# A change to a kernel

A Trainium2 kernel in raw Bass. Each change is traced through the code before it is run; then its result is given, and at the end why.

## The inputs

From the reference program:

~~~python
kernel_name = 'mk_vit_tower_d1_tok_img1024_r4_61b719'
~~~

The reference program's inputs, by name, type and shape:

~~~text
x: float32 [64, 3, 96, 96]
L0_tok_ln1_g: float32 [768]
L0_tok_ln1_b: float32 [768]
L0_tok_W_proj: float32 [768, 256]
L0_tok_b_proj: float32 [256]
L0_tok_ln2_g: float32 [256]
L0_tok_ln2_b: float32 [256]
L0_tok_cls_token: float32 [1, 1, 256]
L0_tok_pos_emb: float32 [1, 37, 256]
L0_attn_Wq: float32 [256, 256]
L0_attn_bq: float32 [256]
L0_attn_Wk: float32 [256, 256]
L0_attn_bk: float32 [256]
L0_attn_Wv: float32 [256, 256]
L0_attn_bv: float32 [256]
L0_attn_Wo: float32 [256, 256]
L0_attn_bo: float32 [256]
L0_ffn_rhs: float32 [256, 256]
~~~

## The kernel

This version passes the check below.

~~~python
from contextlib import ExitStack
import concourse.bass as bass
from concourse import mybir
ALU = mybir.AluOpType
ACT = mybir.ActivationFunctionType
AX = mybir.AxisListType
F32 = mybir.dt.float32
BF16 = mybir.dt.bfloat16
I32 = mybir.dt.int32
P = 128
EPS = 1e-5
INT8_MAX = 127.0
AMAX_FLOOR = 1e-12
ROUND = 12582912.0
RSQRT_SEED = 0x5F3759DF
MASKED = -1e30
def vit_block(nc, x, ln1_g, ln1_b, W_proj, b_proj, ln2_g, ln2_b, cls_token, pos_emb,
              Wq, bq, Wk, bk, Wv, bv, Wo, bo, rhs, c_ident, c_decay, c_even, out):
    B, C, H, W = x.shape
    PS = 16
    NH_, NW = H // PS, W // PS
    NP = NH_ * NW
    T = NP + 1
    D = Wq.shape[0]
    PD = C * PS * PS
    HD = 16
    HEADS = D // HD
    KC = PD // P
    DC = D // P
    HPC = P // (2 * HD)
    HP = HEADS // 2
    VW = 2 * HD + 2
    G = 16
    NG = B // G
    SR = G * NH_
    STRIP = PS * W
    NT_ = G * NP
    TILES = -(-NT_ // P)
    CLS = NT_
    TOK = NT_ + 1
    ROWS = [min(P, TOK - P * t) for t in range(TILES)]
    PROWS = [min(P, NT_ - P * t) for t in range(TILES)]
    CROW = ROWS[-1] - 1
    IB = 2
    NB = G // IB
    JP = 64
    AR = 64 + NP
    SW = DC * 2
    HALF = NT_ // 2
    NX = 2 * KC
    NQK = 4 * DC
    O_BANK, RING, NRING = 4, 5, 3
    O_COL = 512 - HP * VW
    PARTS = ((0, 3), (3, TILES))
    ST = 3
    assert D == 256 and T <= JP and NP <= 64 and NG * G == B and CROW % 32 == 0
    with ExitStack() as ctx:
        def sb(name, shape, dt=F32):
            return ctx.enter_context(nc.sbuf_tensor(name, shape, dt))
        def sem(name):
            return ctx.enter_context(nc.semaphore(name))
        ps = ctx.enter_context(nc.psum_tensor("ps", [P, 8, 512], F32))
        ident = sb("ident", [P, P])
        identb = sb("identb", [P, P], BF16)
        decay = sb("decay", [P, T])
        decayb = sb("decayb", [P, T], BF16)
        even = sb("even", [P, 2])
        wraw = sb("wraw", [P, KC, D])
        wg = sb("wg", [P, KC, D])
        g1 = sb("g1", [P, KC])
        b1 = sb("b1", [P, KC])
        raw4 = sb("raw4", [P, 5, DC, D])
        wT = sb("wT", [P, 4, DC, D])
        rT = sb("rT", [P, DC, D])
        rq = sb("rq", [P, DC, D], BF16)
        rqT = sb("rqT", [P, DC, D], BF16)
        bqc = sb("bqc", [P, DC])
        bkc = sb("bkc", [P, DC])
        bkm = sb("bkm", [P, 2, DC])
        bvc = sb("bvc", [P, DC])
        yb = sb("yb", [P, D])
        g2 = sb("g2", [P, D])
        b2 = sb("b2", [P, D])
        pos = sb("pos", [P, TILES, D])
        ob = sb("ob", [P, D])
        rsc = sb("rsc", [P, 3, DC])
        rsb = sb("rsb", [P, D])
        dg = sb("dg", [P, DC, P])
        ones = sb("ones", [P, P])
        rep = sb("rep", [P, AR], BF16)
        xs = sb("xs", [SR, C, STRIP])
        xn = sb("xn", [SR, NW, KC, P])
        xT = sb("xT", [P, KC, NT_])
        y = sb("y", [P, TILES, D])
        h = sb("h", [P, TILES, D])
        hb = sb("hb", [P, TILES, D])
        hn = sb("hn", [P, TILES, D])
        hT = sb("hT", [P, DC, TOK])
        vs = sb("vs", [P, 2, TILES, HP, VW])
        V = sb("V", [P, G, HP, VW])
        Q = sb("Q", [P, DC, NT_])
        KK = sb("KK", [P, DC, G, 2, T])
        mx = sb("mx", [P, HPC * SW])
        pr_ = sb("probs", [P, HPC * SW, JP])
        pT = sb("pT", [P, DC, HPC, AR])
        den = sb("den", [P, HEADS])
        on = sb("on", [P, D])
        oT = sb("oT", [P, DC, TOK])
        after = raw4[:].rearrange("p i c d -> p (i c) d")
        h2 = after[:, 0:TILES, :]
        zq = after[:, TILES:2 * TILES, :]
        zb = sb("zb", [P, TILES, D], BF16)
        qT = sb("qT", [P, TILES, DC, P], BF16)
        fo = zq
        res = sb("res", [P, TILES, D])
        st1 = sb("st1", [P, NW, 2, 6])
        st2, st3, st4 = (sb(f"st{i}", [P, TILES, 2, 3]) for i in (2, 3, 4))
        mv1 = sb("mv1", [P, NW, 2])
        rn = {i: sb(f"rn{i}", [P, 2, NW]) for i in range(1, 5)}
        nw = sb("nw", [P, 3, NW])
        tick = sb("tick", [1, 1])
        cm = sb("cm", [P, 2, TILES])
        lsc = sb("lsc", [P, 3, TILES])
        vscr = nc.dram_tensor("vscr", (2, TOK, HP * VW), F32, kind="Internal").ap()
        s_ident = sem("s_ident")
        s_wp = sem("s_wp")
        s_const = sem("s_const")
        s_wT = sem("s_wT")
        s_ready = sem("s_ready")
        s_setup_pe = sem("s_setup_pe")
        s_rq = sem("s_rq")
        s_wg = sem("s_wg")
        s_pos = sem("s_pos")
        s_setup_pool = sem("s_setup_pool")
        s_chain = sem("s_chain")
        s_x = sem("s_x")
        s_ln = [None] + [sem(f"s_ln{i}") for i in range(1, 5)]
        s_xn = sem("s_xn")
        s_xt = sem("s_xt")
        s_xe = sem("s_xe")
        s_xa = sem("s_xa")
        s_pj = sem("s_pj")
        s_y = sem("s_y")
        s_z = sem("s_z")
        s_m = sem("s_m")
        s_h = sem("s_h")
        s_hb = sem("s_hb")
        s_hn = sem("s_hn")
        s_ht = sem("s_ht")
        s_he = sem("s_he")
        s_v = sem("s_v")
        s_ve = sem("s_ve")
        s_vst = sem("s_vst")
        s_vld = sem("s_vld")
        s_qk = sem("s_qk")
        s_qe = sem("s_qe")
        s_ke = sem("s_ke")
        s_s = sem("s_s")
        s_sub = sem("s_sub")
        s_exp = sem("s_exp")
        s_pt = sem("s_pt")
        s_pe = [sem("s_pe0"), sem("s_pe1")]
        s_pv = sem("s_pv")
        s_on = sem("s_on")
        s_ot = sem("s_ot")
        s_oe = sem("s_oe")
        s_c0 = sem("s_c0")
        s_c0e = sem("s_c0e")
        s_wo = sem("s_wo")
        s_h2 = sem("s_h2")
        s_zq = sem("s_zq")
        s_zb = sem("s_zb")
        s_qt = sem("s_qt")
        s_qte = sem("s_qte")
        s_ff = sem("s_ff")
        s_fo = sem("s_fo")
        s_res = sem("s_res")
        s_out = sem("s_out")
        block = ctx.enter_context(nc.Block())
        def out_pieces():
            for t in range(TILES):
                r = 0
                while r < PROWS[t]:
                    i, n = divmod(P * t + r, NP)
                    k = min(NP - n, PROWS[t] - r)
                    yield t, r, i, n, k
                    r += k
        PIECES = list(out_pieces())
        NOUT = len(PIECES) + 1
        def units(kind, *idx):
            return [(kind, i) for i in idx]
        T5 = range(TILES)
        GAPS = [(units("wo", *T5), units("st", 0, 1) + units("qk", 4), units("st", 2, 3) + units("qk", 5)),
                (units("ln1", 0) + units("qk", 6, 7) + units("xn", 0, 1, 2),
                 units("xt", 0, 1) + units("xn", 3) + units("xt", 2),
                 units("xn", 4) + units("xt", 3) + units("xn", 5) + units("xt", 4, 5)),
                (units("xt", 6, 7, 8, 9), units("xt", 10, 11) + units("ln4", 0), units("pj", 0)),
                (units("zq", *T5) + units("pj", 1), units("am", 0, 1), units("pj", 2) + units("am", 2, 3, 4)),
                (units("ln2", 0) + units("z", 0, 1, 2) + units("pj", 3), units("rd", 0), units("pj", 4)),
                (units("ln2", 1) + units("z", 3, 4) + units("qt", 0, 1) + units("ff", 0, 1, 2) + units("qt", 2)
                 + units("ff", 3, 4), units("ln3", 0) + units("hn", 0, 1, 2), []),
                (units("ht", 0, 1, 2) + units("vv", 0, 1), units("ln3", 1) + units("hn", 3, 4) + units("vv", 2),
                 units("qk", 0)),
                (units("qk", 1, 2) + units("ht", 3, 4), units("vv", 3), units("vv", 4) + units("qk", 3))]
        FRONT = [u for u in units("st", 0, 1, 2, 3) + units("ln1", 0) + units("xn", *range(NW)) + units("wg", 0)
                 + units("xt", *range(NX)) + units("pj", 0, 1, 2) + units("pos", 0) + units("ln2", 0)
                 + units("z", 0, 1, 2) + units("pj", 3, 4) + units("ln2", 1) + units("z", 3, 4)
                 + units("weights", 0) + units("ln3", 0) + units("hn", 0, 1, 2) + units("ht", 0, 1, 2)
                 + units("vv", 0, 1, 2) + units("ln3", 1) + units("hn", 3, 4) + units("qk", 0, 1, 2, 3)
                 + units("ht", 3, 4) + units("vv", 3, 4) + units("c0", 0)]
        BACK = units("wo", *T5) + units("ln4", 0) + units("zq", *T5) + units("am", *T5) + units("rd", 0) \
            + units("qt", 0, 1, 2) + units("ff", *T5)
        RING_KINDS = ("wo", "qk", "xt", "pj", "qt", "ff", "ht", "vv", "c0")
        BACK_KINDS = ("wo", "ln4", "zq", "am", "rd", "qt", "ff")
        assert len(GAPS) == NB and TILES == 5 and ST * 4 == 2 * NW
        def late(u):
            return u[0] == "qk" and u[1] >= NQK // 2
        def group_of(u, g):
            return g if late(u) else g - 1 if u[0] in BACK_KINDS else g + 1
        class Segment:
            def __init__(self, gaps, back, front, before):
                def runs(u):
                    return late(u) or (back if u[0] in BACK_KINDS else front)
                self.gaps = [[[u for u in part if runs(u)] for part in gap] for gap in gaps]
                order = [u for gap in self.gaps for part in gap for u in part if u[0] in RING_KINDS]
                ring = before.ring if before else []
                assert len(ring) >= NRING or not before
                self.bank, self.prev = {}, {}
                start = before.next_bank if before else 0
                prior = [(u, -1) for u in ring[-NRING:]]
                line = prior + [(u, 0) for u in order]
                for n, u in enumerate(order):
                    self.bank[u] = RING + (start + n) % NRING
                    self.prev[u] = line[n + len(prior) - NRING] if n + len(prior) >= NRING else None
                self.ring, self.next_bank = order or ring, (start + len(order)) % NRING
        PROLOGUE = Segment([(FRONT, [])], False, True, None)
        FIRST = Segment(GAPS, False, True, PROLOGUE)
        SLOT = Segment(GAPS, True, True, FIRST)
        assert SLOT.next_bank == FIRST.next_bank and SLOT.ring[-NRING:] == FIRST.ring[-NRING:]
        LAST = Segment(GAPS, True, False, SLOT)
        EPILOGUE = Segment([(BACK, [])], True, False, LAST)
        def bcast_rows(vec, n):
            return vec.rearrange("(a d) -> a d", a=1).partition_broadcast(n).rearrange("p a d -> p (a d)")
        IDENT_LOADS = [(ident[:], c_ident), (decay[0:NP, :], c_decay), (even[:], c_even)]
        WP_LOADS = []
        for c in range(C):
            for half in range(2):
                WP_LOADS.append((wraw[:, 2 * c + half, :], W_proj[half * P * C:(half + 1) * P * C, :]
                                 .rearrange("(p c) e -> p c e", c=C)[:, c, :]))
            WP_LOADS.append((g1[:, 2 * c:2 * c + 2], ln1_g.rearrange("(h p c) -> p h c", h=2, c=C)[:, :, c]))
            WP_LOADS.append((b1[:, 2 * c:2 * c + 2], ln1_b.rearrange("(h p c) -> p h c", h=2, c=C)[:, :, c]))
        WP_LOADS.append((yb[:], bcast_rows(b_proj, P)))
        CONST_LOADS = [(g2[:], bcast_rows(ln2_g, P)), (b2[:], bcast_rows(ln2_b, P)), (ob[:], bcast_rows(bo, P)),
                       (h[CROW:CROW + 1, TILES - 1, :], cls_token[0, :, :]),
                       (hb[CROW:CROW + 1, TILES - 1, :], pos_emb[0, 0:1, :])]
        for t, r, i, k0, k in PIECES:
            CONST_LOADS.append((pos[r:r + k, t, :], pos_emb[0, 1 + k0:1 + k0 + k, :]))
        for i, w in enumerate((Wq, Wk, Wv, Wo, rhs)):
            CONST_LOADS.append((raw4[:, i, :, :], w.rearrange("(c p) d -> p c d", p=P)))
        for dst, b in ((bqc, bq), (bkc, bk), (bvc, bv)):
            CONST_LOADS.append((dst[:], b.rearrange("(c p) -> p c", p=P)))
        def after(eng, semaphore, count):
            if not isinstance(count, int) or count > 0:
                eng.wait_ge(semaphore, count)
        def slots(eng, slot):
            slot(0, FIRST)
            with eng.Fori(1, NG - 1) as g:
                slot(g, SLOT)
            slot(NG - 1, LAST)
        CHAIN = 163
        def pt_evac(eng, g, b, c):
            eng.wait_ge(s_pt, g * (NB * DC) + b * DC + c + 1)
            src = ps[:, c, :].rearrange("p (n r) -> p n r", n=HPC)[:, :, 0:AR]
            if c:
                ins = eng.activation(pT[:, c, :, :], src, ACT.Copy)
            else:
                ins = eng.tensor_copy(pT[:, c, :, :], src)
            ins.then_inc(s_pe[c], 1)
        def xt_evac(eng, f, i, bank):
            eng.wait_ge(s_xt, f * NX + i + 1)
            j, k = divmod(i, KC)
            dst = xT[:, k, :].rearrange("p (s j u) -> p j u s", j=2, u=3)[:, j]
            src = ps[:, bank, 0:3 * SR].rearrange("p (u s) -> p u s", u=3)
            if i % 2:
                eng.activation(dst, src, ACT.Copy).then_inc(s_xa, 1)
            else:
                eng.tensor_copy(dst, src).then_inc(s_xe, 1)
        @block.sync
        def _(sp):
            for dst, src in IDENT_LOADS:
                sp.dma_start(dst, src).then_inc(s_ident, 16)
            for dst, src in WP_LOADS:
                sp.dma_start(dst, src, allow_slow_non_contiguous=True).then_inc(s_wp, 16)
            for dst, src in CONST_LOADS:
                sp.dma_start(dst, src, allow_slow_non_contiguous=True).then_inc(s_const, 16)
            def values(f):
                after(sp, s_vld, f * 64)
                sp.wait_ge(s_ve, f * (2 * TILES) + 2 * TILES)
                full = P * (TILES - 1)
                for e in range(2):
                    sp.dma_start(vscr[e, 0:full, :].rearrange("(t p) n -> p t n", p=P),
                                 vs[:, e, 0:TILES - 1, :, :].rearrange("p t a b -> p t (a b)")).then_inc(s_vst, 16)
                    sp.dma_start(vscr[e, full:TOK, :],
                                 vs[0:ROWS[-1], e, TILES - 1, :, :].rearrange("p a b -> p (a b)")).then_inc(s_vst, 16)
            def results(g):
                for t in range(TILES):
                    sp.wait_ge(s_res, g * TILES + t + 1)
                    for tt, r, i, k0, k in PIECES:
                        if tt == t:
                            sp.dma_start(out[bass.ds(g * G + i, 1), 1 + k0:1 + k0 + k, :].rearrange("a n d -> (a n) d"),
                                         res[r:r + k, t, :]).then_inc(s_out, 16)
                sp.dma_start(out[bass.ds(g * G, G), 0:1, :].rearrange("i a d -> a i d"),
                             res[CROW:CROW + 1, TILES - 1, :].unsqueeze(1).to_broadcast([1, G, D])
                             ).then_inc(s_out, 16)
            def slot(g, seg):
                if seg is not FIRST:
                    results(g - 1)
                if seg is not LAST:
                    values(g + 1)
            values(0)
            slots(sp, slot)
            results(NG - 1)
            sp.wait_ge(s_out, NG * NOUT * 16)
        @block.gpsimd
        def _(pool):
            def load_x(f):
                after(pool, s_xn, f * NW)
                for c in range(C):
                    src = x[bass.ds(f * G, G), c].rearrange("b (h r) w -> b h (r w)", h=NH_)
                    pool.dma_start(xs[:, c, :], src).then_inc(s_x, 16)
            def tokens(f):
                for t in T5:
                    r = PROWS[t]
                    pool.wait_ge(s_z, f * TILES + t + 1)
                    pool.tensor_tensor(y[0:r, t, :], y[0:r, t, :], g2[0:r, :], ALU.mult).then_inc(s_m, 1)
                    pool.wait_ge(s_m, f * TILES + t + 1)
                    pool.tensor_tensor(h[0:r, t, :], y[0:r, t, :], pos[0:r, t, :], ALU.add).then_inc(s_h, 1)
            def residual(g):
                after(pool, s_h2, g * TILES)
                pool.wait_ge(s_h, g * TILES + TILES)
                for t in T5:
                    r = ROWS[t]
                    pool.tensor_tensor(hb[0:r, t, :], h[0:r, t, :], ob[0:r, :], ALU.add).then_inc(s_hb, 1)
            def results(g):
                for t in T5:
                    r = ROWS[t]
                    pool.wait_ge(s_fo, g * TILES + t + 1)
                    after(pool, s_out, g * (NOUT * 16))
                    pool.tensor_tensor(res[0:r, t, :], fo[0:r, t, :], h2[0:r, t, :], ALU.add).then_inc(s_res, 1)
            def slot(g, seg):
                if seg is not LAST:
                    load_x(g + 1)
                residual(g)
                if seg is not LAST:
                    tokens(g + 1)
                if seg is not FIRST:
                    results(g - 1)
            load_x(0)
            pool.memset(V[:], 0.0).then_inc(s_setup_pool, 1)
            pool.memset(vs[:], 0.0).then_inc(s_setup_pool, 1)
            pool.memset(pr_[:], 0.0).then_inc(s_setup_pool, 1)
            pool.wait_ge(s_setup_pool, 3)
            pool.memset(vs[:, 0, :, :, 2 * HD:2 * HD + 1], 1.0).then_inc(s_setup_pool, 1)
            pool.memset(vs[:, 1, :, :, 2 * HD + 1:VW], 1.0).then_inc(s_setup_pool, 1)
            pool.wait_ge(s_pos, 1)
            tokens(0)
            pool.wait_ge(s_ready, 1)
            slots(pool, slot)
            results(NG - 1)
        @block.scalar
        def _(act):
            def normalise(dst, src, n, r, t):
                return act.activation(dst[0:r, t, :], src[0:r, t, :], ACT.Identity, bias=rn[n][0:r, 1, t:t + 1],
                                      scale=rn[n][0:r, 0, t:t + 1])
            def part_ready(f, n, t):
                for p, (lo, _) in enumerate(PARTS):
                    if t == lo:
                        act.wait_ge(s_ln[n], f * len(PARTS) + p + 1)
            def unit(g, u, seg):
                kind, i = u
                bank, f = seg.bank.get(u), group_of(u, g)
                if kind == "xn":
                    if i == 0:
                        act.wait_ge(s_ln[1], f + 1)
                        after(act, s_xt, f * NX)
                    src = xs[:, :, :].rearrange("p c (r w q) -> p w c r q", w=NW, q=PS)[:, i]
                    act.activation(xn[:, i, :, :].rearrange("p (c h) (r q) -> p c (h r) q", c=C, q=PS), src,
                                   ACT.Identity, bias=rn[1][0:SR, 1, i:i + 1],
                                   scale=rn[1][0:SR, 0, i:i + 1]).then_inc(s_xn, 1)
                elif kind == "z":
                    part_ready(f, 2, i)
                    normalise(y, y, 2, PROWS[i], i).then_inc(s_z, 1)
                elif kind == "hn":
                    part_ready(f, 3, i)
                    if i == 0:
                        after(act, s_ht, f * TILES)
                    normalise(hn, h, 3, ROWS[i], i).then_inc(s_hn, 1)
                elif kind == "zq":
                    if i == 0:
                        act.wait_ge(s_ln[4], f + 1)
                    normalise(zq, h2, 4, ROWS[i], i).then_inc(s_zq, 1)
                elif kind == "xt" and i % 2:
                    xt_evac(act, f, i, bank)
                elif kind == "vv":
                    if i == 0:
                        after(act, s_vst, f * 64)
                    r = ROWS[i]
                    act.wait_ge(s_v, f * TILES + i + 1)
                    src = ps[0:r, bank, 0:D].rearrange("p (a e d) -> p a e d", e=2, d=HD)
                    for e in range(2):
                        act.activation(vs[0:r, e, i, :, e * HD:(e + 1) * HD], src[:, :, e, :],
                                       ACT.Copy).then_inc(s_ve, 1)
                elif kind == "qk" and i % 2:
                    j, c = divmod(i // 2, 2)
                    act.wait_ge(s_qk, f * NQK + i + 1)
                    for e in range(2):
                        act.activation(KK[:, c, j * G // 2:(j + 1) * G // 2, e, 1:T],
                                       ps[:, bank, 0:HALF].rearrange("p (i n) -> p i n", n=NP), ACT.Identity,
                                       bias=bkm[:, e, c:c + 1], scale=even[:, e:e + 1]).then_inc(s_ke, 1)
                elif kind == "c0":
                    act.wait_ge(s_c0, 1)
                    act.activation(oT[:, :, CLS], ps[:, bank, 0:DC], ACT.Copy).then_inc(s_c0e, 1)
                    for c in range(DC):
                        for e in range(2):
                            act.activation(KK[:, c, :, e, 0], ps[:, bank, DC + c:DC + c + 1].to_broadcast([P, G]),
                                           ACT.Identity, bias=bkm[:, e, c:c + 1],
                                           scale=even[:, e:e + 1]).then_inc(s_c0e, 1)
                elif kind == "qt":
                    tiles = range(2 * i, min(2 * i + 2, TILES))
                    r = ROWS[tiles[-1]]
                    act.wait_ge(s_qt, f * 3 + i + 1)
                    src = ps[:, bank, 0:2 * P].bitcast(BF16).rearrange("p (t c n) -> p t c n", t=2, c=DC)
                    act.activation(qT[:, tiles[0]:tiles[-1] + 1, :, 0:r], src[:, 0:len(tiles), :, 0:r],
                                   ACT.Copy).then_inc(s_qte, 1)
            def load_values(g):
                after(act, s_pv, g * NB)
                act.wait_ge(s_vst, g * 64 + 64)
                for e in range(2):
                    act.dma_start(V[64 * e + 1:64 * e + 1 + NP, :, :, :].rearrange("p i a b -> p i (a b)"),
                                  vscr[e, 0:NT_, :].rearrange("(i p) n -> p i n", p=NP)).then_inc(s_vld, 16)
                    act.dma_start(V[64 * e:64 * e + 1, :, :, :].rearrange("p i a b -> p i (a b)"),
                                  vscr[e, CLS:TOK, :].unsqueeze(1).to_broadcast([1, G, HP * VW])
                                  ).then_inc(s_vld, 16)
            def slot(g, seg):
                load_values(g)
                for b in range(NB):
                    act.wait_ge(s_sub, g * NB + b + 1)
                    act.activation(pr_[0:AR, :, 0:T], pr_[0:AR, :, 0:T], ACT.Exp).then_inc(s_exp, 1)
                    for u in seg.gaps[b][0]:
                        unit(g, u, seg)
                    pt_evac(act, g, b, 1)
                    for u in seg.gaps[b][1] + seg.gaps[b][2]:
                        unit(g, u, seg)
            for u in FRONT:
                if u == ("vv", 0):
                    act.wait_ge(s_setup_pool, 5)
                unit(-1, u, PROLOGUE)
            slots(act, slot)
            for u in BACK:
                unit(NG, u, EPILOGUE)
        @block.tensor
        def _(pe):
            def drained(u, group):
                kind, i = u
                if kind == "xt":
                    pe.wait_ge(s_xa if i % 2 else s_xe, group * KC + i // 2 + 1)
                elif kind == "pj":
                    pe.wait_ge(s_y, group * TILES + i + 1)
                elif kind == "ht":
                    pe.wait_ge(s_he, group * TILES + i + 1)
                elif kind == "vv":
                    pe.wait_ge(s_ve, group * (2 * TILES) + 2 * (i + 1))
                elif kind == "qk" and i % 2 == 0:
                    pe.wait_ge(s_qe, group * (NQK // 2) + i // 2 + 1)
                elif kind == "qk":
                    pe.wait_ge(s_ke, group * NQK + i + 1)
                elif kind == "c0":
                    pe.wait_ge(s_c0e, 1 + 2 * DC)
                elif kind == "wo":
                    pe.wait_ge(s_h2, group * TILES + i + 1)
                elif kind == "qt":
                    pe.wait_ge(s_qte, group * 3 + i + 1)
                elif kind == "ff":
                    pe.wait_ge(s_fo, group * TILES + i + 1)
            def unit(g, u, seg):
                kind, i = u
                if kind not in RING_KINDS:
                    return
                bank, f = seg.bank[u], group_of(u, g)
                if seg.prev[u]:
                    prev, back = seg.prev[u]
                    drained(prev, group_of(prev, g) + back)
                if kind == "xt":
                    j, k = divmod(i, KC)
                    if k == 0:
                        pe.wait_ge(s_xn, f * NW + 3 * (j + 1))
                    for w in range(3):
                        mm = pe.transpose(ps[:, bank, w * SR:(w + 1) * SR], xn[:, 3 * j + w, k, :], ident[0:SR, 0:SR])
                    mm.then_inc(s_xt, 1)
                elif kind == "pj":
                    if i == 0:
                        pe.wait_ge(s_xe, f * KC + KC)
                        pe.wait_ge(s_xa, f * KC + KC)
                        if seg is PROLOGUE:
                            pe.wait_ge(s_wg, 1)
                    r = PROWS[i]
                    for k in range(KC):
                        mm = pe.matmul(ps[0:r, bank, 0:D], xT[:, k, P * i:P * i + r], wg[:, k, :],
                                       start=(k == 0), stop=(k == KC - 1))
                    mm.then_inc(s_pj, 1)
                elif kind == "ht":
                    r = ROWS[i]
                    pe.wait_ge(s_hn, f * TILES + i + 1)
                    for c in range(DC):
                        mm = pe.transpose(ps[:, bank, c * P:c * P + r], hn[0:r, i, c * P:(c + 1) * P],
                                          ident[0:r, 0:r])
                    mm.then_inc(s_ht, 1)
                elif kind == "vv":
                    r = ROWS[i]
                    pe.wait_ge(s_he, f * TILES + i + 1)
                    for c in range(DC):
                        mm = pe.matmul(ps[0:r, bank, 0:D], hT[:, c, P * i:P * i + r], wT[:, 2, c, :],
                                       start=(c == 0), stop=(c == DC - 1))
                    mm.then_inc(s_v, 1)
                elif kind == "qk":
                    j, c, kk = i // 4, i // 2 % 2, i % 2
                    if i == 0:
                        pe.wait_ge(s_he, f * TILES + 3)
                    for k in range(DC):
                        mm = pe.matmul(ps[:, bank, 0:HALF], wT[:, kk, k, c * P:(c + 1) * P],
                                       hT[:, k, j * HALF:(j + 1) * HALF], start=(k == 0), stop=(k == DC - 1))
                    mm.then_inc(s_qk, 1)
                elif kind == "c0":
                    for which in (2, 1):
                        for c in range(DC):
                            at = (2 - which) * DC + c
                            for k in range(DC):
                                mm = pe.matmul(ps[:, bank, at:at + 1], wT[:, which, k, c * P:(c + 1) * P],
                                               hT[:, k, CLS:TOK], start=(k == 0), stop=(k == DC - 1),
                                               skip_group_check=True)
                    mm.then_inc(s_c0, 1)
                elif kind == "wo":
                    r = ROWS[i]
                    if i == 0:
                        pe.wait_ge(s_oe, (f + 1) * NB)
                    for c in range(DC):
                        mm = pe.matmul(ps[0:r, bank, 0:D], oT[:, c, P * i:P * i + r], wT[:, 3, c, :],
                                       start=(c == 0), stop=(c == DC - 1))
                    mm.then_inc(s_wo, 1)
                elif kind == "qt":
                    tiles = range(2 * i, min(2 * i + 2, TILES))
                    pe.wait_ge(s_zb, f * TILES + tiles[-1] + 1)
                    for t in tiles:
                        r = ROWS[t]
                        for c in range(DC):
                            at = (t % 2 * DC + c) * P
                            mm = pe.transpose(ps[:, bank, 0:2 * P].bitcast(BF16)[:, at:at + r],
                                              zb[0:r, t, c * P:(c + 1) * P], identb[0:r, 0:r])
                    mm.then_inc(s_qt, 1)
                elif kind == "ff":
                    r = ROWS[i]
                    pe.wait_ge(s_qte, f * 3 + i // 2 + 1)
                    for c in range(DC):
                        mm = pe.matmul(ps[0:r, bank, 0:D], qT[:, i, c, 0:r], rq[:, c, :],
                                       start=(c == 0), stop=(c == DC - 1))
                    mm.then_inc(s_ff, 1)
            def scores(g, b):
                if b == 0:
                    pe.wait_ge(s_qe, g * (NQK // 2) + NQK // 4)
                    pe.wait_ge(s_ke, g * NQK + NQK // 2)
                if b == NB // 2:
                    pe.wait_ge(s_qe, g * (NQK // 2) + NQK // 2)
                    pe.wait_ge(s_ke, g * NQK + NQK)
                after(pe, s_pe[0], g * NB + b)
                after(pe, s_pe[1], g * NB + b)
                for s in range(HPC):
                    pe.matmul(ps[0:AR, s, 0:SW * T], rep[0:NP, :],
                              decayb[0:NP, :].unsqueeze(1).to_broadcast([NP, SW, T]), start=True, stop=True)
                for c in range(DC):
                    for a in range(2):
                        for s in range(HPC):
                            i = b * IB + a
                            mm = pe.matmul(ps[64 * a:64 * a + NP, s, c * 2 * T:(c + 1) * 2 * T],
                                           Q[32 * s:32 * s + 32, c, i * NP:(i + 1) * NP],
                                           KK[32 * s:32 * s + 32, c, i, :, :].rearrange("p e n -> p (e n)"),
                                           start=False, stop=True, skip_group_check=True)
                mm.then_inc(s_s, 1)
            def prob_transposes(g, b):
                pe.wait_ge(s_exp, g * NB + b + 1)
                for c in range(DC):
                    for s in range(HPC):
                        n = s * SW + c * 2
                        mm = pe.transpose(ps[:, c, s * P:s * P + AR],
                                          pr_[0:AR, n:n + 2, :].rearrange("p e n -> p (e n)"), ident[0:AR, 0:AR])
                    mm.then_inc(s_pt, 1)
            def attend(g, b):
                if b == 0:
                    pe.wait_ge(s_vld, g * 64 + 64)
                after(pe, s_oe, g * NB + b)
                for c in range(DC):
                    pe.wait_ge(s_pe[c], g * NB + b + 1)
                    for s in range(HPC):
                        hp = c * HPC + s
                        for a in range(2):
                            mm = pe.matmul(ps[64 * a:64 * a + NP, O_BANK, O_COL + hp * VW:O_COL + (hp + 1) * VW],
                                           pT[:, c, s, 64 * a:64 * a + NP],
                                           V[:, b * IB + a, hp, :], start=True, stop=True,
                                           skip_group_check=True)
                mm.then_inc(s_pv, 1)
            def out_transposes(g, b):
                pe.wait_ge(s_on, g * NB + b + 1)
                for c in range(DC):
                    mm = pe.transpose(ps[:, O_BANK, c * P:c * P + AR], on[0:AR, c * P:(c + 1) * P],
                                      ident[0:AR, 0:AR])
                mm.then_inc(s_ot, 1)
            def slot(g, seg):
                for b in range(NB):
                    scores(g, b)
                    if b > 0:
                        out_transposes(g, b - 1)
                    elif seg is not FIRST:
                        out_transposes(g - 1, NB - 1)
                    for u in seg.gaps[b][0]:
                        unit(g, u, seg)
                    prob_transposes(g, b)
                    for u in seg.gaps[b][1]:
                        unit(g, u, seg)
                    attend(g, b)
                    for u in seg.gaps[b][2]:
                        unit(g, u, seg)
            def setup_weights():
                pe.wait_ge(s_const, 16 * len(CONST_LOADS))
                for i in range(5):
                    for c in range(DC):
                        for k in range(DC):
                            mm = pe.transpose(ps[:, i, k * D + c * P:k * D + (c + 1) * P],
                                              raw4[:, i, c, k * P:(k + 1) * P], ident[:])
                    mm.then_inc(s_setup_pe, 1)
                pe.wait_ge(s_wT, 4)
                for c in range(DC):
                    mm = pe.matmul(ps[:, 0, 0:D], bvc[:, c:c + 1].to_broadcast([P, P]), wT[:, 3, c, :],
                                   start=(c == 0), stop=(c == DC - 1))
                mm.then_inc(s_setup_pe, 1)
                pe.wait_ge(s_rq, 1)
                for m in range(DC):
                    for c in range(DC):
                        mm = pe.transpose(ps[:, 1, :].bitcast(BF16)[:, c * D + m * P:c * D + (m + 1) * P],
                                          rqT[:, m, c * P:(c + 1) * P], identb[:])
                mm.then_inc(s_setup_pe, 1)
                pe.matmul(ps[:, 2, 0:D], ones[:], dg[:, :, :], start=True, stop=True).then_inc(s_setup_pe, 1)
            pe.wait_ge(s_ident, 16 * len(IDENT_LOADS))
            pe.wait_ge(s_wp, 16 * len(WP_LOADS))
            for k in range(KC):
                mm = pe.matmul(ps[:, O_BANK, 0:D], b1[:, k:k + 1].to_broadcast([P, P]), wraw[:, k, :],
                               start=(k == 0), stop=(k == KC - 1))
            mm.then_inc(s_setup_pe, 1)
            for u in FRONT:
                if u[0] == "weights":
                    setup_weights()
                unit(-1, u, PROLOGUE)
            pe.wait_ge(s_ready, 1)
            pe.wait_ge(s_c0e, 1 + 2 * DC)
            slots(pe, slot)
            out_transposes(NG - 1, NB - 1)
            for u in BACK:
                unit(NG, u, EPILOGUE)
        @block.vector
        def _(dve):
            done, base = [0], [0]
            def mark(ins):
                done[0] += 1
                ins.then_inc(s_chain, 1)
            def settle():
                dve.wait_ge(s_chain, base[0] + done[0])
            def step(ins):
                mark(ins)
                settle()
            def rsqrt(mean, out, lo, hi, r, final):
                v, t, o = nw[0:r, 0, lo:hi], nw[0:r, 1, lo:hi], nw[0:r, 2, lo:hi]
                settle()
                step(dve.tensor_scalar(t.bitcast(I32), v.bitcast(I32), 1, None, ALU.logical_shift_right))
                step(dve.tensor_scalar(o.bitcast(I32), t.bitcast(I32), -1.0, float(RSQRT_SEED), ALU.mult, ALU.add))
                for i in range(3):
                    step(dve.tensor_tensor(t, o, o, ALU.mult))
                    step(dve.scalar_tensor_tensor(t, t, -0.5, v, ALU.mult, ALU.mult))
                    step(dve.scalar_tensor_tensor(out[0:r, 0, lo:hi] if i == 2 else o, t, 1.5, o,
                                                  ALU.add, ALU.mult))
                dve.scalar_tensor_tensor(out[0:r, 1, lo:hi], mean, -1.0, out[0:r, 0, lo:hi],
                                         ALU.mult, ALU.mult).then_inc(final, 1)
            def token_norm(st, out, lo, hi, final):
                mean, diff, v = cm[:, 0, lo:hi], cm[:, 1, lo:hi], nw[:, 0, lo:hi]
                settle()
                mark(dve.tensor_tensor(diff, st[:, lo:hi, 0, 1], st[:, lo:hi, 1, 1], ALU.subtract))
                mark(dve.tensor_tensor(v, st[:, lo:hi, 0, 2], st[:, lo:hi, 1, 2], ALU.add))
                mark(dve.tensor_tensor(mean, st[:, lo:hi, 0, 1], st[:, lo:hi, 1, 1], ALU.add))
                settle()
                mark(dve.scalar_tensor_tensor(diff, diff, 0.25, diff, ALU.mult, ALU.mult))
                mark(dve.tensor_scalar(v, v, 1.0 / D, EPS, ALU.mult, ALU.add))
                mark(dve.tensor_scalar(mean, mean, 0.5, None, ALU.mult))
                settle()
                mark(dve.tensor_tensor(v, v, diff, ALU.add))
                rsqrt(mean, out, lo, hi, P, final)
            def stats(st, t, r, src):
                mark(dve.bn_stats(st[0:r, t, :, :].rearrange("p a b -> p (a b)"), src))
            def unit(g, u, seg):
                kind, i = u
                bank, f = seg.bank.get(u), group_of(u, g)
                if kind == "st":
                    if i == 0:
                        dve.wait_ge(s_x, f * (16 * C) + 16 * C)
                    for n in range(i * ST, (i + 1) * ST):
                        w, hf = divmod(n, 2)
                        src = xs[:, :, :].rearrange("p c (h r w q) -> p w h c r q", h=2, w=NW, q=PS)[:, w, hf]
                        mark(dve.bn_stats(st1[0:SR, w, hf, :], src))
                elif kind == "ln1":
                    settle()
                    dve.tensor_copy(tick[:], st1[0:1, 0, 0, 0:1])
                    for w in range(NW):
                        mark(dve.bn_aggr(mv1[0:SR, w, :], st1[0:SR, w, :, :]))
                    settle()
                    mark(dve.tensor_scalar(nw[0:SR, 0, :], mv1[0:SR, :, 1], EPS, None, ALU.add))
                    rsqrt(mv1[0:SR, :, 0], rn[1], 0, NW, SR, s_ln[1])
                elif kind == "ln2":
                    token_norm(st2, rn[2], *PARTS[i], s_ln[2])
                elif kind == "ln3":
                    for t in range(*PARTS[i]):
                        dve.wait_ge(s_h, f * TILES + t + 1)
                        stats(st3, t, ROWS[t], h[0:ROWS[t], t, :])
                    token_norm(st3, rn[3], *PARTS[i], s_ln[3])
                elif kind == "ln4":
                    token_norm(st4, rn[4], 0, TILES, s_ln[4])
                elif kind == "am":
                    r = ROWS[i]
                    dve.wait_ge(s_zq, f * TILES + i + 1)
                    mark(dve.tensor_reduce(lsc[0:r, 0, i:i + 1], zq[0:r, i, :], AX.X, ALU.max,
                                           apply_absolute_value=True))
                elif kind == "rd":
                    settle()
                    step(dve.tensor_scalar(lsc[:, 1, :], lsc[:, 0, :], AMAX_FLOOR, 1.0 / INT8_MAX,
                                           ALU.max, ALU.mult))
                    step(dve.reciprocal(lsc[:, 2, :], lsc[:, 1, :]))
                    for t in T5:
                        r = ROWS[t]
                        mark(dve.tensor_scalar(zq[0:r, t, :], zq[0:r, t, :], lsc[0:r, 2, t:t + 1], ROUND,
                                               ALU.mult, ALU.add))
                    settle()
                    for t in T5:
                        r = ROWS[t]
                        dve.tensor_scalar(zb[0:r, t, :], zq[0:r, t, :], ROUND, None, ALU.subtract).then_inc(s_zb, 1)
                elif kind == "xt" and i % 2 == 0:
                    xt_evac(dve, f, i, bank)
                elif kind == "pj":
                    r = PROWS[i]
                    dve.wait_ge(s_pj, f * TILES + i + 1)
                    dve.tensor_tensor(y[0:r, i, :], ps[0:r, bank, 0:D], yb[0:r, :], ALU.add).then_inc(s_y, 1)
                    dve.wait_ge(s_y, f * TILES + i + 1)
                    stats(st2, i, r, y[0:r, i, :])
                elif kind == "ht":
                    r = ROWS[i]
                    dve.wait_ge(s_ht, f * TILES + i + 1)
                    dve.tensor_copy(hT[:, :, P * i:P * i + r],
                                    ps[:, bank, 0:DC * P].rearrange("p (c n) -> p c n", c=DC)[:, :, 0:r]
                                    ).then_inc(s_he, 1)
                elif kind == "qk" and i % 2 == 0:
                    j, c = divmod(i // 2, 2)
                    dve.wait_ge(s_qk, f * NQK + i + 1)
                    dve.tensor_scalar(Q[:, c, j * HALF:(j + 1) * HALF], ps[:, bank, 0:HALF], bqc[:, c:c + 1],
                                      float(HD) ** -0.5, ALU.add, ALU.mult).then_inc(s_qe, 1)
                elif kind == "wo":
                    r = ROWS[i]
                    dve.wait_ge(s_wo, f * TILES + i + 1)
                    dve.wait_ge(s_hb, f * TILES + i + 1)
                    after(dve, s_res, f * TILES)
                    dve.tensor_tensor(h2[0:r, i, :], ps[0:r, bank, 0:D], hb[0:r, i, :], ALU.add).then_inc(s_h2, 1)
                    dve.wait_ge(s_h2, f * TILES + i + 1)
                    stats(st4, i, r, h2[0:r, i, :])
                elif kind == "ff":
                    r = ROWS[i]
                    dve.wait_ge(s_ff, f * TILES + i + 1)
                    dve.scalar_tensor_tensor(fo[0:r, i, :], ps[0:r, bank, 0:D], lsc[0:r, 1, i:i + 1], rsb[0:r, :],
                                             ALU.mult, ALU.mult).then_inc(s_fo, 1)
            def softmax(g, b):
                dve.wait_ge(s_s, g * NB + b + 1)
                S = ps[0:AR, 0:HPC, 0:SW * T].rearrange("p s (m n) -> p s m n", n=T)
                rowmax = mx[0:AR, :].rearrange("p (s m) -> p s m", s=HPC)
                step(dve.tensor_reduce(rowmax, S, AX.X, ALU.max))
                dve.tensor_tensor(pr_[0:AR, :, 0:T].rearrange("p (s m) n -> p s m n", s=HPC), S,
                                  rowmax.unsqueeze(3).to_broadcast([AR, HPC, SW, T]), ALU.subtract).then_inc(s_sub, 1)
            def norm(g, b):
                dve.wait_ge(s_pv, g * NB + b + 1)
                O = ps[0:AR, O_BANK, O_COL:O_COL + HP * VW].rearrange("p (a v) -> p a v", v=VW)
                step(dve.reciprocal(den[0:AR, :].rearrange("p (a e) -> p a e", e=2), O[:, :, 2 * HD:VW]))
                dve.tensor_tensor(on[0:AR, :].rearrange("p (a e d) -> p a e d", e=2, d=HD),
                                  O[:, :, 0:2 * HD].rearrange("p a (e d) -> p a e d", e=2),
                                  den[0:AR, :].rearrange("p (a e) -> p a e", e=2).unsqueeze(3)
                                  .to_broadcast([AR, HP, 2, HD]), ALU.mult).then_inc(s_on, 1)
            def ot_evac(g, b):
                dve.wait_ge(s_ot, g * NB + b + 1)
                i = b * IB
                dve.tensor_copy(oT[:, :, i * NP:(i + 2) * NP].rearrange("p c (a n) -> p c a n", a=2),
                                ps[:, O_BANK, 0:DC * P].rearrange("p (c a n) -> p c a n", c=DC, a=2)[:, :, :, 0:NP]
                                ).then_inc(s_oe, 1)
            def slot(g, seg):
                for b in range(NB):
                    softmax(g, b)
                    if b > 0:
                        ot_evac(g, b - 1)
                    elif seg is not FIRST:
                        ot_evac(g - 1, NB - 1)
                    for u in seg.gaps[b][0]:
                        unit(g, u, seg)
                    pt_evac(dve, g, b, 0)
                    for u in seg.gaps[b][1]:
                        unit(g, u, seg)
                    norm(g, b)
                    for u in seg.gaps[b][2]:
                        unit(g, u, seg)
            def setup_projection():
                dve.wait_ge(s_wp, 16 * len(WP_LOADS))
                for k in range(KC):
                    mark(dve.tensor_scalar(wg[:, k, :], wraw[:, k, :], g1[:, k:k + 1], None, ALU.mult))
                settle()
                dve.wait_ge(s_setup_pe, 1)
                dve.tensor_tensor(yb[:], ps[:, O_BANK, 0:D], yb[:], ALU.add).then_inc(s_wg, 1)
                dve.wait_ge(s_wg, 1)
            def setup_tokens():
                dve.wait_ge(s_const, 16 * len(CONST_LOADS))
                for t in T5:
                    r = PROWS[t]
                    mark(dve.tensor_tensor(pos[0:r, t, :], pos[0:r, t, :], b2[0:r, :], ALU.add))
                c1 = slice(CROW, CROW + 1)
                mark(dve.tensor_tensor(h[c1, TILES - 1, :], h[c1, TILES - 1, :], hb[c1, TILES - 1, :], ALU.add))
                settle()
                dve.tensor_copy(identb[:], ident[:]).then_inc(s_pos, 1)
            def setup_weights():
                mark(dve.tensor_copy(decayb[0:NP, :], decay[0:NP, :]))
                for e in range(2):
                    mark(dve.tensor_scalar(bkm[:, e, :], bkc[:], even[:, e:e + 1], None, ALU.mult))
                mark(dve.tensor_copy(rep[0:NP, 0:NP], ident[0:NP, 0:NP]))
                mark(dve.tensor_copy(rep[0:NP, 64:64 + NP], ident[0:NP, 0:NP]))
                for i in range(4):
                    dve.wait_ge(s_setup_pe, i + 2)
                    dve.tensor_copy(wT[:, i, :, :].rearrange("p k d -> p (k d)"), ps[:, i, :]).then_inc(s_wT, 1)
                dve.wait_ge(s_setup_pe, 6)
                step(dve.tensor_copy(rT[:, :, :].rearrange("p k d -> p (k d)"), ps[:, 4, :]))
                step(dve.tensor_reduce(rsc[:, 0, :], rT[:], AX.X, ALU.max, apply_absolute_value=True))
                step(dve.tensor_scalar(rsc[:, 1, :], rsc[:, 0, :], AMAX_FLOOR, 1.0 / INT8_MAX, ALU.max, ALU.mult))
                step(dve.reciprocal(rsc[:, 2, :], rsc[:, 1, :]))
                for m in range(DC):
                    mark(dve.tensor_scalar(rT[:, m, :], rT[:, m, :], rsc[:, 2, m:m + 1], ROUND, ALU.mult, ALU.add))
                    mark(dve.tensor_scalar(dg[:, m, :], ident[:], rsc[:, 1, m:m + 1], None, ALU.mult))
                settle()
                dve.tensor_scalar(rqT[:], rT[:], ROUND, None, ALU.subtract).then_inc(s_rq, 1)
                dve.wait_ge(s_setup_pe, 7)
                mark(dve.tensor_tensor(ob[:], ps[:, 0, 0:D], ob[:], ALU.add))
                dve.wait_ge(s_setup_pe, 8)
                mark(dve.tensor_copy(rq[:].rearrange("p k d -> p (k d)"), ps[:, 1, 0:D].bitcast(BF16)))
                dve.wait_ge(s_setup_pe, 9)
                mark(dve.tensor_copy(rsb[:], ps[:, 2, 0:D]))
                settle()
                dve.memset(ps[:, O_BANK, :], 1.0).then_inc(s_ready, 1)
            for m in (lsc, st2, st3, st4):
                mark(dve.memset(m[:], 1.0))
            mark(dve.memset(ones[:], 1.0))
            mark(dve.memset(rep[:], 0.0))
            for u in FRONT:
                if u[0] == "wg":
                    setup_projection()
                elif u[0] == "pos":
                    setup_tokens()
                elif u[0] == "weights":
                    setup_weights()
                unit(-1, u, PROLOGUE)
            slot(0, FIRST)
            before = done[0]
            with dve.Fori(1, NG - 1) as g:
                base[0] = (g - 1) * CHAIN
                slot(g, SLOT)
                assert done[0] - before == CHAIN, done[0] - before
            base[0] = (NG - 3) * CHAIN
            slot(NG - 1, LAST)
            ot_evac(NG - 1, NB - 1)
            for u in BACK:
                unit(NG, u, EPILOGUE)
_INS = ['x', 'L0_tok_ln1_g', 'L0_tok_ln1_b', 'L0_tok_W_proj', 'L0_tok_b_proj', 'L0_tok_ln2_g', 'L0_tok_ln2_b',
        'L0_tok_cls_token', 'L0_tok_pos_emb', 'L0_attn_Wq', 'L0_attn_bq', 'L0_attn_Wk', 'L0_attn_bk', 'L0_attn_Wv',
        'L0_attn_bv', 'L0_attn_Wo', 'L0_attn_bo', 'L0_ffn_rhs']
_OUT = ((64, 37, 256), 'float32')
def constants():
    import numpy as np
    i, j = np.arange(1, 37)[:, None], np.arange(37)[None, :]
    head = np.arange(128) // 16
    return {"c_ident": np.eye(128, dtype=np.float32),
            "c_decay": np.where(j > i, MASKED, j - i).astype(np.float32),
            "c_even": np.stack([head % 2 == 0, head % 2 == 1], axis=1).astype(np.float32)}
def kernel(**inputs):
    import numpy as np
    import concourse.bacc as bacc
    from concourse.bass_utils import run_bass_kernel_spmd
    nc = bacc.Bacc("TRN2", target_bir_lowering=False, num_devices=1)
    arrays, args = {}, []
    for name, value in [(n, inputs[n]) for n in _INS] + list(constants().items()):
        a = np.ascontiguousarray(value)
        arrays[f"in_{name}"] = a
        args.append(nc.dram_tensor(f"in_{name}", a.shape, mybir.dt.from_np(a.dtype), kind="ExternalInput").ap())
    args.append(nc.dram_tensor("out_0", _OUT[0], F32, kind="ExternalOutput").ap())
    vit_block(nc, *args)
    r = run_bass_kernel_spmd(nc, [arrays], core_ids=[0])
    return r.results[0]["out_0"]
~~~

## The check

Each version is built for the chip and then run in the instruction-level simulator with its race detector on. The run must end, and the outputs must be finite and agree with the reference within bounds. A version can fail by a data race, a semaphore race, a deadlock, NaN or inf, wrong values, a read of memory that it has not written, or a refusal by the build. The simulator fills memory that was never written with NaN and refuses most reads of bytes that still belong to an earlier tile.

## Change 1, to the kernel above

~~~diff
--- before.py
+++ after.py
@@ -320,7 +320,7 @@
             values(0)
             slots(sp, slot)
             results(NG - 1)
-            sp.wait_ge(s_out, NG * NOUT * 16)
+            sp.wait_ge(s_out, NG * NOUT * 16 + 1)
         @block.gpsimd
         def _(pool):
             def load_x(f):
@@ -345,17 +345,18 @@
                 for t in T5:
                     r = ROWS[t]
                     pool.wait_ge(s_fo, g * TILES + t + 1)
-                    after(pool, s_out, g * (NOUT * 16))
+                    pool.wait_ge(s_out, g * (NOUT * 16) + 1)
                     pool.tensor_tensor(res[0:r, t, :], fo[0:r, t, :], h2[0:r, t, :], ALU.add).then_inc(s_res, 1)
             def slot(g, seg):
                 if seg is not LAST:
                     load_x(g + 1)
-                residual(g)
                 if seg is not LAST:
                     tokens(g + 1)
                 if seg is not FIRST:
                     results(g - 1)
+                residual(g)
             load_x(0)
+            pool.memset(res[:], 0.0).then_inc(s_out, 1)
             pool.memset(V[:], 0.0).then_inc(s_setup_pool, 1)
             pool.memset(vs[:], 0.0).then_inc(s_setup_pool, 1)
             pool.memset(pr_[:], 0.0).then_inc(s_setup_pool, 1)
@@ -770,7 +771,6 @@
                     r = ROWS[i]
                     dve.wait_ge(s_wo, f * TILES + i + 1)
                     dve.wait_ge(s_hb, f * TILES + i + 1)
-                    after(dve, s_res, f * TILES)
                     dve.tensor_tensor(h2[0:r, i, :], ps[0:r, bank, 0:D], hb[0:r, i, :], ALU.add).then_inc(s_h2, 1)
                     dve.wait_ge(s_h2, f * TILES + i + 1)
                     stats(st4, i, r, h2[0:r, i, :])
~~~

### Trace

1. The diff in order:
- sync: the final `s_out` wait rises by 1.
- gpsimd `results`: `after(pool, s_out, g*(NOUT*16))` becomes an unconditional wait for that plus 1.
- gpsimd `slot`: `residual(g)` (reads `h`, `ob`; writes `hb`; increments `s_hb`) moves behind `tokens(g+1)` and `results(g-1)`.
- gpsimd setup: a memset of `res` increments `s_out` by 1.
- vector `wo`: the wait on `s_res` before writing `h2` goes.

2. Constants. B=64, G=16, so NG=4. NP=36, NT_=576, TILES=5, TOK=577, ROWS=[128,128,128,128,65], PROWS last 64, CROW=64. The slots are g=0 (FIRST), 1 and 2 (SLOT), 3 (LAST).

3. `s_out` counts. Can the +1 be confused with a DMA's 16? The first DMA out of `res` waits on `s_res`, which follows `pool.wait_ge(s_out, 1)` in `results(0)`. That wait can only be met by the memset. For g=1 the threshold is NOUT*16+1, the sum of the memset and all DMAs of group 0; group 1's first DMA cannot issue before the first pool add of group 1. At t=1 and later the threshold is already met. Final total is 4*NOUT*16+1, equal to the sync wait. The counts close. The Trainium skill's DMA page, in its rules, asks for a dedicated semaphore that is 0 at first DMA use and for waits on multiples of 16; this breaks that convention. No printed line shows a builder check for it, so it remains a small risk of refusal.

4. The memset itself: `res[:]` is an SBUF fp32 tile on gpsimd, legal. Its later writer is gpsimd after the `s_out` wait. Closed.

5. The removed `s_res` wait. Can vector write `h2` of group f while pool reads `h2` of f-1? `wo` waits `s_hb >= f*TILES+i+1`. For f=1, i=0 that is 6, given by the first add of `residual(1)`, which in slot 1 now follows `results(0)`. The adds of `results(0)` come earlier on the same queue and each core takes the same partitions in order, by the GPSIMD page; completion of the residual add needs all cores. The old reads are behind it. `zq(f)` by scalar, which overwrites `fo`, follows `s_ln[4]`, hence these `wo` units. For f=3, `residual(3)` follows `results(2)` in LAST. Closed.

6. Deadlock through the move? In slot 1 `results(0)` waits `s_fo` from `ff` units of group 0, in gap 5 of slot 1. Those need `wo` of group 0, which needs `s_hb >= 5` from `residual(0)` in slot 0. `residual(0)` follows `tokens(1)`, which waits `s_z` 6..10, made by `z` units in gaps 4 and 5 of slot 0; those need `x` of group 1 from `load_x(1)`, issued first. No cycle. In slot 1 `residual(1)` waits `s_h2 >= 5`, met in gap 0. Closed.

7. Does `residual(g)` still read group g's `h`? `h` has one copy: `h = sb("h", [P, TILES, D])`. `tokens(f)` writes it: `pool.tensor_tensor(h[0:r, t, :], y[0:r, t, :], pos[0:r, t, :], ALU.add)`. Slot 0 by hand:
- before slots, `tokens(0)` fills `h` with group 0, `s_h`=5;
- `tokens(1)` overwrites rows 0:PROWS of all five tiles with group 1, `s_h`=10;
- `residual(0)` waits `s_h >= 5`, already met, and computes `hb = h + ob` from group 1's tokens.

In slot 1, `wo` of group 0 computes `h2 = ps + hb`, attention output of images 0..15 plus residual of images 16..31. Slot 1 likewise gives group 1 the tokens of group 2, and slot 2 gives group 2 those of group 3. LAST has no `tokens`, so group 3 is right. The class row at partition 64 of tile 4 is never rewritten by tokens, but all patch rows are wrong.

8. Is the overwrite also a race? `tokens(1)` and `residual(0)` are on the same queue and same partitions, so ordered, deterministically wrong. The other readers of `h`: vector `ln3` of group 0 precedes `s_ln[3]`, waited by scalar's `hn`, which precedes scalar's `z` of group 1 that `tokens(1)` waits on. The former ordering through `s_h2` is not needed. Closed.

9. `hb`: `residual(g)` overwrites it after `after(pool, s_h2, g*TILES)`, so vector's reads of group g-1 are finished. Closed.

10. Weighing. The certain fault on every schedule is the stale-order read of step 7: finite values, with the residual of a different image in 48 of 64 images, carried through `h2` into both `ln4` and `res`. The mixed increment of `s_out` is only a possible refusal. The forecast is a run that ends with finite but wrong outputs.

Verdict before the run: it gives wrong values (chance of passing: 3 in 100).

### Result

The version failed with a data race.

~~~text
RaceCondition: Single-core race (core 0)
READ(h) without proper synchronization with prior op WRITE(h) which is Pool instruction #37, but this READ is only synchronized with Pool instructions through #36.
Prior Instruction I-429 :  PL TensorTensor wait:S[s_m]>=10 out=[dt.float32@h_set+1024:[[1280, 64], [1, 256]]] in=[dt.float32@y_set+1024:[[1280, 64], [1, 256]], dt.float32@pos_set+1024:[[1280, 64], [1, 256]]] op=AluOpType.add  update:S[s_h]++1
Current Instruction I-435 :  PL TensorTensor out=[dt.float32@hb_set+1024:[[1280, 65], [1, 256]]] in=[dt.float32@h_set+1024:[[1280, 65], [1, 256]], dt.float32@ob_set:[[256, 65], [1, 256]]] op=AluOpType.add  update:S[s_hb]++1
~~~

## Trying a fix

Step 7 found the fault. I-429, Pool #37, is the add of `tokens(1)` into tile 4 of `h`; I-435 is the add of `residual(0)` there, synchronized only through #36. Its `s_h` wait for 5 counts no group 1 add. `residual(g)` must precede `tokens(g + 1)`, yet follow `results(g - 1)`.

~~~diff
--- before.py
+++ after.py
@@ -351,9 +351,9 @@
                 if seg is not LAST:
                     load_x(g + 1)
-                if seg is not LAST:
-                    tokens(g + 1)
                 if seg is not FIRST:
                     results(g - 1)
                 residual(g)
+                if seg is not LAST:
+                    tokens(g + 1)
             load_x(0)
             pool.memset(res[:], 0.0).then_inc(s_out, 1)
~~~

`residual(g)` now reads group g's `h`, and its `s_hb` still follows the `h2` reads of `results(g - 1)`, so the dropped `s_res` wait stays covered. `tokens(g + 1)` now waits behind `s_fo`; vector issues `ff` 4 in the first part of gap 5 and `ln3` in the second, so no cycle arises. The remaining risk is `s_out`, raised by a memset and by DMAs, whose first DMA the failed run never reached. The counts close, so a pass is likely. Chance of passing: 87 in 100.

The patched version passed the check.

The run confirms the order `results(g - 1)`, `residual(g)`, `tokens(g + 1)` and the count of `s_out` with the memset's 1 in it; the patched version was not run on a chip. The patch cures the fault and keeps `wo` without its `s_res` wait. It gives up an overlap: in the slots after FIRST, `tokens(g + 1)` can no longer start before the last `ff` unit of group g-1.

## Why change 1 failed

The rule is that the detector does not take Pool queue order alone as synchronising a read with an earlier write; a wait or an explicit drain has to cover that write. The message gives it. The wait on `s_m` before the last add of `tokens(1)` covers what was issued up to the multiply, which likely explains why tiles 0 to 3 draw no report.

Before the change, `residual(g)` stood ahead of `tokens(g + 1)`, so its `s_h` wait counted every Pool add into `h` issued up to then.

On a chip, both operands start at partition 0, so the same cores serve the same rows; the GPSIMD page warns only of different cores. The pair itself is likely harmless there, but the misplaced call still gives group 0 the tokens of group 1, so the output would be wrong (not run).

The trace in hindsight. Step 8 went wrong: "on the same queue and same partitions, so ordered, deterministically wrong". It took queue order as enough for the detector on a Pool read after a Pool write, without comparing counts. Step 7 had already written them down: `s_h`=10 after `tokens(1)`, against a wait of 5.

The code shows that a Pool result is guarded by a wait even on its own queue: `pool.wait_ge(s_m, f * TILES + t + 1)` stands between a multiply and the add that reads it. The last add had no such wait before `residual(0)`. Step 7's data fault is real by the code, but the detector stops at the race first, so step 10 ranked the outcomes wrongly.

The counts in steps 3, 5, 6 and 9 hold. The refusal suspected in step 3, mixed increments on `s_out`, is not borne out: the patched version still adds 1 to `s_out` from a memset and passes.

To carry over. When a change moves a Pool reader behind a later group's writer of the same single buffer, compare the reader's semaphore threshold with the count after the last write. A threshold met by the earlier group leaves a race for the detector even on one queue, unless another wait or an explicit drain covers the last write, and it is a read of the wrong data either way.
